# Embedding lookup, ReLU linear attention, then softmax attention over eight blocks

A Trainium2 kernel in raw Bass, and a series of changes to it. Each change is traced through the code, then its result is given.

The kernel handles eight blocks of 256 tokens in two software-pipelined phases. In phase 1, `body(b)` works on three blocks: embedding, projection and first norm for block b + 1, linear attention and second norm for block b, and q, k, v for block b - 1, whose q and k are split into three bf16 parts in `qk_parts` and stored to DRAM by the sync engine. In phase 2, `body(b, u, ...)` finds the score maxima of block b + 1, takes the exponentials of block b and finishes block b - 1, with two copies of most stack and output buffers. The tensor, scalar and vector engines share one PSUM tensor `ps` of eight banks under fixed bank numbers. Order between engines comes from counting semaphores alone: producers post with `then_inc`, consumers wait for counts, most of them built from the block index, and the helper `wait` skips constants that are not positive.

## The inputs

The reference program's inputs, by name, type and shape:

~~~text
x: int32 [8, 256]
L0_tok_embeddings: float32 [8000, 128]
L0_tok_project_kernel: float32 [128, 256]
L0_attn_qkv_weight: float32 [768, 256]
L0_attn_proj_weight: float32 [256, 256]
L0_attn_proj_bias: float32 [256]
L0_ffn_g_info: float32 [12, 2, 256]
L0_ffn_W_qkv: float32 [256, 768]
L0_ffn_W_proj: float32 [256, 256]
L0_ffn_b_proj: float32 [256]
~~~

## The kernel

This version passes the check below. Parts that the changes do not touch are left out, as marked.

~~~python
from contextlib import ExitStack
import concourse.bass as bass
from concourse import mybir
F32 = mybir.dt.float32
BF16 = mybir.dt.bfloat16
I32 = mybir.dt.int32
U32 = mybir.dt.uint32
ALU = mybir.AluOpType
ACT = mybir.ActivationFunctionType
AX = mybir.AxisListType
RMAX = bass.bass_isa.ReduceOp.max
P = 128
LN_EPS = 1e-5
DEN_EPS = 1e-15
BIG = 1e30
def lm_tower(nc, x, embeddings, tok_kernel, attn_qkv_t, attn_proj_t, attn_bias,
             ffn_g, ffn_qkv, ffn_proj, ffn_bias, out):
    NB, S = 8, 256
    assert tuple(x.shape) == (P, NB * S // P)
    C = tok_kernel.shape[1]
    VOCAB = embeddings.shape[0]
    T = S // P
    KC = C // P
    AD = 8
    AH = P // AD
    FD = 16
    FH = C // FD
    HH = FH // 2
    REG = 5
    NQ = S + REG
    PARTS = 3
    Q_PART = (0, 0, 0, 1, 1, 2)
    K_PART = (0, 1, 2, 0, 1, 0)
    ROW_CLASS = FD * len(Q_PART)
    ROW_MAX = ROW_CLASS + 2
    ROWS = ROW_MAX + 2
    NDMA = 2 * len(Q_PART) + 2
    GH = 4
    NG = FH // GH
    UNITS = FH + 2
    WIN = 32
    parts_dram = nc.dram_tensor("qk_parts", [NB, C, 2 * PARTS, S], BF16).ap()
    class_dram = nc.dram_tensor("class_rows", [4, NB * S], BF16).ap()
    max_dram = nc.dram_tensor("max_rows", [NB, 2, FH, NQ], BF16).ap()
    with ExitStack() as ctx:
        def sb(name, shape, dt=F32):
            return ctx.enter_context(nc.sbuf_tensor(name, shape, dt))
        def sem(name):
            return ctx.enter_context(nc.semaphore(name))
        ps = ctx.enter_context(nc.psum_tensor("ps", [P, 8, 512], F32))
# ... lines 51 to 222 left out
        LOADS = 10
        def wait(eng, s, value):
            if not isinstance(value, int) or value > 0:
                eng.wait_ge(s, value)
        carriers = []
        def wait_apart(eng, s, value):
            eng.wait_ge(s, value)
            if not isinstance(value, int):
                carriers.append(s)
                own = slice(len(carriers), len(carriers) + 1)
                if eng is nc.vector:
                    nc.vector.memset(carry_dve[:, own], 0.0)
                else:
                    nc.gpsimd.tensor_tensor(carry_pool[:, own], carry_pool[:, 0:1], carry_pool[:, 0:1], ALU.add)
        def phase1(eng, body):
            body(-1, False, False, True)
            body(0, True, False, True)
            with eng.Fori(1, NB - 1) as b:
                body(b, True, True, True)
            body(NB - 1, True, True, False)
            body(NB, False, True, False)
        def phase2(eng, body):
            body(-1, 1, False, False, True)
            body(0, 0, True, False, True)
            with eng.Fori(0, NB // 2 - 1) as i:
                body(i * 2 + 1, 1, True, True, True)
                body(i * 2 + 2, 0, True, True, True)
            body(NB - 1, 1, True, True, False)
            body(NB, 0, False, True, False)
        block = ctx.enter_context(nc.Block())
        @block.sync
        def _(sp):
# ... lines 255 to 264 left out
            def store_parts(p):
                sp.wait_ge(part2_ready, p + 1)
                sp.dma_start(parts_dram[p].rearrange("(k p) c t -> p k (c t)", p=P),
                             qk_parts[:, :, :, :].rearrange("p (k c) e t -> p k (c e t)", k=KC)
                             ).then_inc(parts_stored, 16)
            with sp.Fori(0, NB) as p:
                store_parts(p)
            def load_stack_parts(b, u, half):
                heads = slice(half * HH, (half + 1) * HH)
                view = parts_dram[b].rearrange("(h d) c t -> d h c t", d=FD)
                for n, (qp, kp) in enumerate(zip(Q_PART, K_PART)):
                    rows = slice(n * FD, (n + 1) * FD)
                    sp.dma_start(q_st[u][rows, heads, 0:S], view[:, heads, qp, :]).then_inc(stack_in[half], 16)
                    sp.dma_start(k_st[u][rows, heads, :], view[:, heads, PARTS + kp, :]).then_inc(stack_in[half], 16)
            def load_stack_classes(b, u, half):
                heads = slice(half * HH, (half + 1) * HH)
                rows = slice(ROW_CLASS, ROW_MAX)
                for st, c in ((q_st, 0), (k_st, 2)):
                    src = class_dram.rearrange("c (b t) -> b c t", b=NB)[b, c:c + 2, :]
                    sp.dma_start(st[u][rows, heads, 0:S],
                                 src.unsqueeze(1).to_broadcast([2, HH, S])).then_inc(stack_in[half], 16)
            def load_stack(b, u, half):
                load_stack_parts(b, u, half)
                load_stack_classes(b, u, half)
            def send_max_rows(b, u, half):
                sp.wait_ge(mrow_ready, 2 * b + half + 1)
                heads = slice(half * HH, (half + 1) * HH)
                sp.dma_start(max_dram[b, :, heads, 0:S].rearrange("c h q -> h c q"),
                             mrow[:, half, :, 0:S]).then_inc(mrow_out, 16)
                for c in range(2):
                    dst = max_dram[b, c, heads, S:NQ].rearrange("(j g) q -> j g q", g=GH)
                    src = mrow[0:HH // GH, half, c, S:S + P].rearrange("j (g w) -> j g w", w=WIN)
                    sp.dma_start(dst, src[:, :, WIN - REG:WIN]).then_inc(mrow_out, 16)
                sp.wait_ge(mrow_out, b * 96 + 48 * (half + 1))
                sp.dma_start(q_st[u][ROW_MAX:ROWS, heads, :], max_dram[b, :, heads, :]).then_inc(mrow_in[half], 16)
            sp.wait_ge(st_const, 6)
            sp.wait_ge(parts_stored, 16)
            for half in range(2):
                load_stack_parts(0, 0, half)
# ... lines 304 to 306 left out
            for half in range(2):
                load_stack_classes(0, 0, half)
            sp.wait_ge(parts_stored, 16 * NB)
            for half in range(2):
                sp.wait_ge(stack_in[half], 16 * NDMA)
                load_stack(1, 1, half)
            def body(b, u, cur, prev, nxt, load):
                if cur:
                    send_max_rows(b, u, 1)
                if load:
                    sp.wait_ge(s2_mm, b * FH + HH)
                    load_stack(b + 2, u, 0)
                if nxt:
                    send_max_rows(b + 1, 1 - u, 0)
                if prev:
                    sp.wait_ge(out_ready, b)
                    sp.dma_start(out[b - 1].rearrange("(t p) c -> p t c", p=P),
                                 fin[1 - u][:, :].rearrange("p (t c) -> p t c", t=T)).then_inc(out_stored, 16)
                if load:
                    sp.wait_ge(s2_mm, b * FH + FH)
                if prev and cur:
                    sp.wait_ge(out_stored, b * 16)
                if load:
                    load_stack(b + 2, u, 1)
            body(-1, 1, False, False, True, False)
            body(0, 0, True, False, True, True)
            with sp.Fori(0, (NB - 4) // 2) as i:
                body(i * 2 + 1, 1, True, True, True, True)
                body(i * 2 + 2, 0, True, True, True, True)
# ... lines 336 to 338 left out
            body(NB, 0, False, True, False, False)
            sp.wait_ge(out_stored, 16 * NB)
        @block.gpsimd
        def _(pool):
# ... lines 343 to 359 left out
            def gather(n):
                if not isinstance(n, int) or n > 0:
                    wait_apart(pool, gathered, n * 16 * T)
                nc.gpsimd.tensor_copy(ids_now[:, :], ids[:, bass.ds(n * T, T)]).then_inc(ids_ready, 1)
                wait(pool, embt_tr, n)
                wait_apart(pool, ids_ready, n + 1)
                for t in range(T):
                    nc.gpsimd.indirect_dma_start(
                        out=emb[:, t, :], out_offset=None, in_=embeddings,
                        in_offset=bass.IndirectOffsetOnAxis(ap=ids_now[:, t:t + 1].bitcast(U32), axis=0),
                    ).then_inc(gathered, 16)
            pool.wait_ge(loaded, 16 * LOADS)
            gather(0)
            def body(b, cur, prev, nxt):
                n, p = b + 1, b - 1
                if nxt:
                    pool.wait_ge(xn1_ready, n + 1)
                    nc.gpsimd.tensor_tensor(
                        h_all[:, n, :].rearrange("p (t c) -> p t c", t=T),
                        h_all[:, n, :].rearrange("p (t c) -> p t c", t=T),
                        b_attn[:, :].unsqueeze(1).to_broadcast([P, T, C]), ALU.add).then_inc(hb_ready, 1)
                if cur and nxt:
                    gather_next(n)
                if prev:
                    pool.wait_ge(part1_ready, p + 1)
                    nc.gpsimd.tensor_tensor(qk_parts[:, :, 2, :], qk_rest[:, :, :], qk_parts[:, :, 1, :],
                                            ALU.subtract).then_inc(part2_ready, 1)
            def gather_next(n):
                gather(n + 1)
# ... lines 389 to 398 left out
            for p in range(NB - 3, NB):
                pool.wait_ge(part1_ready, p + 1)
                nc.gpsimd.tensor_tensor(qk_parts[:, :, 2, :], qk_rest[:, :, :], qk_parts[:, :, 1, :],
                                        ALU.subtract).then_inc(part2_ready, 1)
            pool.wait_ge(ext_ready, 2)
            nc.gpsimd.partition_all_reduce(exta[:, :], ext[:, :], P, RMAX).then_inc(exta_ready, 1)
            def fill(b, u):
                for half in range(2):
                    heads = slice(half * HH, (half + 1) * HH)
                    wait_apart(pool, stack_in[half], b * (16 * NDMA) + 16 * NDMA)
                    nc.gpsimd.tensor_copy(q_st[u][0:ROW_CLASS, heads, S:NQ],
                                          q_st[u][0:ROW_CLASS, heads, 0:REG]).then_inc(qx_ready[half], 1)
                wait(pool, v2_ready, NB)
                if not isinstance(b, int) or b > 1:
                    wait_apart(pool, pv_mm, b * NG - NG)
                nc.gpsimd.tensor_copy(v_st[u][:, :, :, 0:FD],
                                      v_all[:, b, :].rearrange("p (t h d) -> p t h d", t=T, h=FH)
                                      ).then_inc(vst_ready, 1)
                wait(pool, out_ready, b - 1)
                nc.gpsimd.tensor_tensor(
                    resid[u][:, :].rearrange("p (t c) -> p t c", t=T),
# ... lines 420 to 428 left out
        def _(act):
            act.wait_ge(g_sum, 1)
            nc.scalar.activation(gnrm[:, :], ps[:, 0, 0:KC], ACT.Sqrt).then_inc(g_root, 1)
            act.wait_ge(const_dve, 5)
            def body(b, cur, prev, nxt):
                n, p = b + 1, b - 1
                if cur:
                    act.wait_ge(q1_mm, b + 1)
                    nc.scalar.activation(q1_t[:, :, :], ps[:, 3, :].rearrange("p (k t) -> p k t", k=KC),
                                         ACT.Relu).then_inc(q1_ready, 1)
                    act.wait_ge(kv_mm, b * T + 2)
                    nc.scalar.activation(kv[:, 1, :, 0:P], ps[:, 5, :].rearrange("p (k t) -> p k t", k=4),
                                         ACT.Relu).then_inc(kv1_ready, 1)
                if prev:
                    act.wait_ge(xn2t_tr, p + 1)
                    nc.scalar.activation(xn2_t[:, :, :], ps[:, 2, :].rearrange("p (k t) -> p k t", k=KC),
                                         ACT.Copy).then_inc(xn2t_ready, 1)
                if nxt:
                    act.wait_ge(embt_tr, n + 1)
                    nc.scalar.activation(emb_t[:, :], ps[:, 0, 0:S], ACT.Copy).then_inc(embt_ready, 1)
                    act.wait_ge(h_mm, n + 1)
                    nc.scalar.activation(h_all[:, n, :], ps[:, 1, :], ACT.Copy).then_inc(h_saved, 1)
                    act.wait_ge(ln1_var, n + 1)
                    nc.scalar.activation(sd1[:, :], mv1[:, :, 1], ACT.Sqrt, bias=eps_t[:, 0:1]).then_inc(ln1_root, 1)
                if prev:
                    for i in range(2):
                        act.wait_ge(qk2_mm, p * 2 + i + 1)
                        nc.scalar.activation(qkf[:, :, i, :], ps[:, 6 + i, :].rearrange("p (k t) -> p k t", k=KC),
                                             ACT.Copy).then_inc(qkf_ready, 1)
                    act.wait_ge(qkf_ready, p * 2 + 1)
                    nc.scalar.activation(qsq[:, :, :], qkf[:, :, 0, :], ACT.Square).then_inc(qsq_ready, 1)
                    act.wait_ge(v2_mm, p + 1)
                    nc.scalar.activation(v_all[:, p, :], ps[:, 3, :], ACT.Copy).then_inc(v2_ready, 1)
                    act.wait_ge(rest_ready, p + 1)
                    nc.scalar.activation(qk_parts[:, :, 1, :], qk_rest[:, :, :], ACT.Copy).then_inc(part1_ready, 1)
                    act.wait_ge(dots_mm, p + 1)
                    nc.scalar.activation(dots[:, 0:REG], ps[:, 0, REG:2 * REG], ACT.Copy)
                    nc.scalar.activation(dots[:, REG:S], ps[:, 0, REG:S], ACT.Copy).then_inc(dots_ready, 1)
                if cur:
                    act.wait_ge(mixt_tr, b + 1)
                    nc.scalar.activation(mix_t[:, :, :], ps[:, 2, :].rearrange("p (k t) -> p k t", k=KC),
                                         ACT.Copy).then_inc(mixt_ready, 1)
                if prev:
                    act.wait_ge(dott_tr, p + 1)
                    by = ps[:, 5, 0:T * P].rearrange("p (t g c) -> p t g c", t=T, g=4)
                    nc.scalar.activation(nrm[:, :, :, :], by[:, :, 2:4, 0:HH], ACT.Sqrt).then_inc(nrm_ready, 1)
                if nxt:
                    act.wait_ge(xn1t_tr, n + 1)
                    nc.scalar.activation(xn1_t[:, :, :], ps[:, 2, :].rearrange("p (k t) -> p k t", k=KC),
                                         ACT.Copy).then_inc(xn1t_ready, 1)
                if cur:
                    act.wait_ge(ln2_var, b + 1)
                    nc.scalar.activation(sd2[:, :], mv2[:, :, 1], ACT.Sqrt, bias=eps_t[:, 0:1]).then_inc(ln2_root, 1)
            phase1(act, body)
            act.wait_ge(clst_tr, 1)
            nc.scalar.activation(cls_t[:, :], ps[0:4 * NB * T, 7, 0:P], ACT.Copy).then_inc(clst_ready, 1)
            def group_out(b, u, j):
                act.wait_ge(pv_mm, b * NG + j + 1)
                nc.scalar.activation(pv[u][:, j, :], ps[:, 6, 0:NQ], ACT.Copy).then_inc(pv_ready, 1)
            def body(b, u, cur, prev, nxt):
                for h in range(FH):
                    if cur:
                        j = h // GH
                        act.wait_ge(s2_mm, b * FH + h + 1)
                        if h % GH == 0:
                            wait(act, pv_mm, b * NG + j - 1)
                        nc.scalar.activation(ex[j % 2][:, h % GH, :, :],
                                             ps[:, 2 + 2 * (h % 2):4 + 2 * (h % 2), 0:NQ],
                                             ACT.Exp).then_inc(ex_ready, 1)
                    if prev and h == 3:
                        group_out(b - 1, 1 - u, NG - 1)
                    if cur and h in (6, 10, 14):
                        group_out(b, u, (h - 6) // 4)
                    if prev and h == 12:
                        act.wait_ge(attt_tr, b)
                        nc.scalar.activation(att_t[:, :, :], ps[:, 7, :].rearrange("p (k t) -> p k t", k=KC),
                                             ACT.Copy).then_inc(attt_ready, 1)
            phase2(act, body)
        @block.vector
        def _(dve):
# ... lines 509 to 531 left out
                nc.vector.tensor_scalar(g_dot[:, k, :], head_of[:, :], gnrm[:, k:k + 1], None,
                                        ALU.mult).then_inc(g_ready, 1)
            def body(b, cur, prev, nxt):
                n, p = b + 1, b - 1
                if cur:
                    dve.wait_ge(kv_mm, b * T + 1)
                    nc.vector.tensor_scalar(kv[:, 0, :, 0:P], ps[:, 4, :].rearrange("p (k t) -> p k t", k=4),
                                            0.0, None, ALU.max).then_inc(kv0_ready, 1)
                    dve.wait_ge(vk_mm, b + 1)
                    prod = ps[:, 3, 0:KC * (P + 1)].rearrange("p (k c) -> p k c", k=KC)
                    nc.vector.tensor_tensor(
                        vk[:, :, 0:P], prod[:, :, 0:P],
                        blk8[:, :, :].rearrange("p h e -> p (h e)").unsqueeze(1).to_broadcast([P, KC, P]), ALU.mult)
                    nc.vector.tensor_tensor(
                        vk[:, :, P:P + AH], prod[:, :, P:P + 1].to_broadcast([P, KC, AH]),
                        blk8[:, :, 0].unsqueeze(1).to_broadcast([P, KC, AH]), ALU.mult).then_inc(vk_ready, 1)
                if nxt:
                    wait_apart(dve, h_saved, n + 1)
                    hv = h_all[:, n, :].rearrange("p (t c) -> p t c", t=T)
                    for t in range(T):
                        nc.vector.bn_stats(bst1[:, t, :], hv[:, t, :]).then_inc(ln1_stats, 1)
                    wait_apart(dve, ln1_stats, n * T + T)
                    for t in range(T):
                        ins = nc.vector.bn_aggr(mv1[:, t, :], bst1[:, t, :])
                    ins.then_inc(ln1_var, 1)
                    dve.wait_ge(ln1_root, n + 1)
                    nc.vector.reciprocal(rs1[:, :], sd1[:, :]).then_inc(ln1_scale, 1)
                    dve.wait_ge(ln1_scale, n + 1)
                    for t in range(T):
                        ins = nc.vector.tensor_scalar(xn1[:, t, :], hv[:, t, :], mv1[:, t, 0:1], rs1[:, t:t + 1],
                                                      ALU.subtract, ALU.mult)
                    ins.then_inc(xn1_ready, 1)
                if prev:
                    dve.wait_ge(qkf_ready, p * 2 + 2)
                    src = qkf[:, :, :, :].rearrange("p k c t -> p (k c) t")
                    nc.vector.tensor_copy(qk_parts[:, :, 0, :], src).then_inc(part0_ready, 1)
                    dve.wait_ge(part0_ready, p + 1)
                    nc.vector.tensor_tensor(qk_rest[:, :, :], src, qk_parts[:, :, 0, :],
                                            ALU.subtract).then_inc(rest_ready, 1)
                if cur:
                    dve.wait_ge(nd_mm, b + 1)
                    by = ps[:, 4:6, 0:KC * (P + AH)].rearrange("p t (k c) -> p t k c", k=KC)
                    nc.vector.tensor_scalar(den[:, :, :, :], by[:, :, :, P:P + AH], DEN_EPS, None,
                                            ALU.add).then_inc(den_ready, 1)
                    dve.wait_ge(den_ready, b + 1)
                    nc.vector.reciprocal(rden[:, :, :, :], den[:, :, :, :]).then_inc(rden_ready, 1)
                    dve.wait_ge(rden_ready, b + 1)
                    for t in range(T):
                        ins = nc.vector.tensor_tensor(
                            mix[:, t, :, :, :], by[:, t, :, 0:P].rearrange("p k (h e) -> p k h e", h=AH),
                            rden[:, t, :, :].unsqueeze(3).to_broadcast([P, KC, AH, AD]), ALU.mult)
                    ins.then_inc(mix_ready, 1)
                if prev:
                    dve.wait_ge(nrm_ready, p + 1)
                    nc.vector.reciprocal(rnrm[:, :, :, :], nrm[:, :, :, :]).then_inc(rnrm_ready, 1)
                    dve.wait_ge(rnrm_ready, p + 1)
                    sims = ps[:, 5, 0:T * P].rearrange("p (t g c) -> p t g c", t=T, g=4)
                    nc.vector.tensor_tensor(cosb[:, :, :, :], sims[:, :, 0:2, 0:HH], rnrm[:, :, :, :],
                                            ALU.mult).then_inc(cos_ready, 1)
                    dve.wait_ge(cos_ready, p + 1)
                    nc.vector.tensor_reduce(sim_all[:, bass.ds(p * T, T)], cosb[:, :, :, :], axis=AX.XY,
                                            op=ALU.add).then_inc(sim_ready, 1)
                if cur:
                    dve.wait_ge(proj_mm, b + 1)
                    dve.wait_ge(hb_ready, b + 1)
                    nc.vector.tensor_tensor(h_all[:, b, :], ps[:, 4, :], h_all[:, b, :], ALU.add).then_inc(h1_ready, 1)
                    wait_apart(dve, h1_ready, b + 1)
                    h1v = h_all[:, b, :].rearrange("p (t c) -> p t c", t=T)
                    for t in range(T):
                        nc.vector.bn_stats(bst2[:, t, :], h1v[:, t, :]).then_inc(ln2_stats, 1)
                    wait_apart(dve, ln2_stats, b * T + T)
                    for t in range(T):
                        ins = nc.vector.bn_aggr(mv2[:, t, :], bst2[:, t, :])
                    ins.then_inc(ln2_var, 1)
                    dve.wait_ge(ln2_root, b + 1)
                    nc.vector.reciprocal(rs2[:, :], sd2[:, :]).then_inc(ln2_scale, 1)
                    dve.wait_ge(ln2_scale, b + 1)
                    for t in range(T):
                        ins = nc.vector.tensor_scalar(xn2[:, t, :], h1v[:, t, :], mv2[:, t, 0:1], rs2[:, t:t + 1],
                                                      ALU.subtract, ALU.mult)
                    ins.then_inc(xn2_ready, 1)
                if prev:
                    dve.wait_ge(parts_stored, p * 16 + 16)
            phase1(dve, body)
            for u in range(2):
                nc.vector.memset(q_st[u][ROW_CLASS:ROWS, :, :], 1.0).then_inc(st_const, 1)
                nc.vector.memset(k_st[u][ROW_CLASS:ROWS, :, :], 1.0).then_inc(st_const, 1)
                dve.wait_ge(st_const, 3 * u + 2)
                nc.vector.memset(q_st[u][ROW_CLASS:ROW_CLASS + 1, :, S:NQ], 0.0).then_inc(st_const, 1)
                nc.vector.memset(v_st[u][:, :, :, FD:2 * FD], 1.0).then_inc(cls_step, 1)
            dve.wait_ge(sim_ready, NB)
            nc.vector.tensor_reduce(ext[:, 0:1], sim_all[:, :], axis=AX.X, op=ALU.max).then_inc(ext_ready, 1)
            nc.vector.tensor_reduce(ext[:, 1:2], sim_all[:, :], axis=AX.X, op=ALU.min,
# ... lines 625 to 646 left out
            def split_max(b, half):
                dve.wait_ge(mxt_tr, b * 2 + half + 1)
                wait(dve, mrow_out, b * 96 + 48 * half - 48)
                nc.vector.tensor_scalar(mrow[:, half, 0, :], ps[0:HH, 7, 0:3 * P], -1.0, None,
                                        ALU.mult).then_inc(mhi_ready, 1)
                dve.wait_ge(mhi_ready, b * 2 + half + 1)
                nc.vector.scalar_tensor_tensor(out=mrow[:, half, 1, :], in0=ps[0:HH, 7, 0:3 * P], scalar=-1.0,
                                               in1=mrow[:, half, 0, :], op0=ALU.mult,
                                               op1=ALU.subtract).then_inc(mrow_ready, 1)
            def max_of(b, v, half, to):
                dve.wait_ge(s1_mm, b * UNITS + v + 1)
                if v % (HH + 1) == 0:
                    wait(dve, mxt_tr, b * 2 + half - 1)
                nc.vector.tensor_reduce(to, ps[:, v % 2, :].rearrange("p (t q) -> p t q", t=2), axis=AX.X,
                                        op=ALU.max).then_inc(max_ready, 1)
            def normalise(b, what):
                rows, dst, rs = ((P, att[:, 0], rsum), (P, att[:, 1], rsum), (REG, attx[:, :, :], rsumx))[what]
                by = ps[0:rows, 7, :].rearrange("p (h c) -> p h c", h=FH)
                dve.wait_ge(tok_tr, b * 3 + what + 1)
                nc.vector.reciprocal(rs[:, :], by[:, :, FD]).then_inc(rsum_ready, 1)
                dve.wait_ge(rsum_ready, b * 3 + what + 1)
                nc.vector.tensor_tensor(dst, by[:, :, 0:FD], rs[:, :].unsqueeze(2).to_broadcast([rows, FH, FD]),
                                        ALU.mult).then_inc(tok_ready, 1)
            def body(b, u, cur, prev, nxt):
                for h in range(FH):
                    half, hh = h // HH, h % HH
                    if nxt:
                        max_of(b + 1, h + half, half, mx[:, half, hh:hh + HH + 1:HH])
                        if hh == HH - 1:
                            max_of(b + 1, h + half + 1, half, mx[:, half, 2 * HH:2 * HH + 2])
                    if cur and h == 1:
                        split_max(b, 1)
                    if prev and h == 4:
                        normalise(b - 1, 0)
                    if prev and h == 6:
                        normalise(b - 1, 1)
                    if prev and h == 8:
                        normalise(b - 1, 2)
                        dve.wait_ge(tok_ready, b * 3)
                        nc.vector.tensor_tensor(att[0:REG, 0], att[0:REG, 0], attx[:, :, :],
                                                ALU.add).then_inc(reg_sum, 1)
                        dve.wait_ge(reg_sum, b)
                        nc.vector.tensor_scalar(att[0:REG, 0], att[0:REG, 0], 0.5, None,
                                                ALU.mult).then_inc(att_ready, 1)
                    if nxt and h == 10:
                        split_max(b + 1, 0)
                    if prev and h == 13:
                        dve.wait_ge(out_mm, b)
                        dve.wait_ge(resid_ready, b)
                        if not cur and not nxt:
                            dve.wait_ge(out_stored, 16 * (NB - 2))
                        nc.vector.tensor_tensor(fin[1 - u][:, :], ps[:, 7, :], resid[1 - u][:, :],
                                                ALU.add).then_inc(out_ready, 1)
            phase2(dve, body)
        @block.tensor
        def _(pe):
            mm = nc.tensor.matmul
# ... lines 704 to 709 left out
            def to_channels(src, bank):
                for k in range(KC):
                    for t in range(T):
                        ins = nc.tensor.transpose(ps[:, bank, k * S + t * P:k * S + (t + 1) * P],
                                                  src[:, t, k * P:(k + 1) * P], ident[:, :])
                return ins
            def body(b, cur, prev, nxt):
                n, p = b + 1, b - 1
                if cur:
                    pe.wait_ge(xn1t_ready, b + 1)
                    for m in range(KC):
                        for k in range(KC):
                            ins = mm(ps[:, 3, m * S:(m + 1) * S], w_aqkv[:, k, m * P:(m + 1) * P], xn1_t[:, k, :],
                                     start=(k == 0), stop=(k == KC - 1))
                    ins.then_inc(q1_mm, 1)
                    wait(pe, h1_ready, b)
                    for t in range(T):
                        for k in range(KC):
                            ins = mm(ps[:, 4 + t, :], xn1_t[:, k, t * P:(t + 1) * P], w_aqkv[:, k, C:3 * C],
                                     start=(k == 0), stop=(k == KC - 1))
                        ins.then_inc(kv_mm, 1)
                if prev:
                    pe.wait_ge(xn2_ready, p + 1)
                    pe.wait_ge(xn1t_ready, NB if not nxt and not cur else n)
                    to_channels(xn2, 2).then_inc(xn2t_tr, 1)
                if nxt:
                    pe.wait_ge(gathered, n * (16 * T) + 16 * T)
                    for t in range(T):
                        ins = nc.tensor.transpose(ps[:, 0, t * P:(t + 1) * P], emb[:, t, :], ident[:, :])
                    ins.then_inc(embt_tr, 1)
                if cur:
                    pe.wait_ge(kv0_ready, b + 1)
                    pe.wait_ge(kv1_ready, b + 1)
                    pe.wait_ge(q1_ready, b + 1)
                    for k in range(KC):
                        for t in range(T):
                            ins = mm(ps[:, 3, k * (P + 1):(k + 1) * (P + 1)], kv[:, t, k, 0:P], kv[:, t, KC + k, :],
                                     start=(t == 0), stop=(t == T - 1))
                    ins.then_inc(vk_mm, 1)
                if nxt:
                    pe.wait_ge(embt_ready, n + 1)
                    wait(pe, h_saved, n)
                    for t in range(T):
                        ins = mm(ps[:, 1, t * C:(t + 1) * C], emb_t[:, t * P:(t + 1) * P], w_tok[:, :],
                                 start=True, stop=True)
                    ins.then_inc(h_mm, 1)
                if prev:
                    pe.wait_ge(xn2t_ready, p + 1)
                    wait(pe, g_step, 3)
                    for i in range(2):
                        for m in range(KC):
                            for k in range(KC):
                                ins = mm(ps[:, 6 + i, m * S:(m + 1) * S],
                                         w_fqkv[:, k, i * C + m * P:i * C + (m + 1) * P], xn2_t[:, k, :],
                                         start=(k == 0), stop=(k == KC - 1))
                        ins.then_inc(qk2_mm, 1)
                if cur:
                    pe.wait_ge(vk_ready, b + 1)
                    for t in range(T):
                        for k in range(KC):
                            ins = mm(ps[:, 4 + t, k * (P + AH):(k + 1) * (P + AH)], q1_t[:, k, t * P:(t + 1) * P],
                                     vk[:, k, :], start=True, stop=True)
                    ins.then_inc(nd_mm, 1)
                if prev:
                    if cur:
                        pe.wait_ge(vk_ready, b + 1)
                    for t in range(T):
                        for k in range(KC):
                            ins = mm(ps[:, 3, t * C:(t + 1) * C], xn2_t[:, k, t * P:(t + 1) * P],
                                     w_fqkv[:, k, 2 * C:3 * C], start=(k == 0), stop=(k == KC - 1))
                    ins.then_inc(v2_mm, 1)
                    pe.wait_ge(qsq_ready, p + 1)
                    pe.wait_ge(g_ready, KC)
                    for g in range(4):
                        w = g_dot[:, g, :] if g < KC else head_of[:, :]
                        r = qkf[:, g, 0, :] if g < KC else qsq[:, g - KC, :]
                        ins = mm(ps[32 * g:32 * g + 32, 0, 0:S], w, r, start=True, stop=True)
                    ins.then_inc(dots_mm, 1)
                if cur:
                    pe.wait_ge(mix_ready, b + 1)
                    if prev:
                        pe.wait_ge(xn2t_ready, p + 1)
                    to_channels(mix[:, :, :, :, :].rearrange("p t k h e -> p t (k h e)"), 2).then_inc(mixt_tr, 1)
                if prev:
                    pe.wait_ge(dots_ready, p + 1)
                    for t in range(T):
                        ins = nc.tensor.transpose(ps[:, 5, t * P:(t + 1) * P], dots[:, t * P:(t + 1) * P], ident[:, :])
                    ins.then_inc(dott_tr, 1)
                if cur:
                    pe.wait_ge(mixt_ready, b + 1)
                    for t in range(T):
                        for k in range(KC):
                            ins = mm(ps[:, 4, t * C:(t + 1) * C], mix_t[:, k, t * P:(t + 1) * P], w_aproj[:, k, :],
                                     start=(k == 0), stop=(k == KC - 1))
                    ins.then_inc(proj_mm, 1)
                if nxt:
                    pe.wait_ge(xn1_ready, n + 1)
                    to_channels(xn1, 2).then_inc(xn1t_tr, 1)
            phase1(pe, body)
            pe.wait_ge(zsum_ready, 1)
            pe.wait_ge(qkf_ready, 2 * NB)
            mm(ps[:, 7, 0:1], ones[:, :], zsum[:, 1:2], start=True, stop=True).then_inc(zall_mm, 1)
            pe.wait_ge(cls_ready, 1)
            nc.tensor.transpose(ps[0:4 * NB * T, 7, 0:P], cls[:, :, :].rearrange("p c s -> p (c s)"),
                                ident[:, :]).then_inc(clst_tr, 1)
            pe.wait_ge(clst_ready, 1)
            pe.wait_ge(v2_ready, NB)
            pe.wait_ge(dots_ready, NB)
            pe.wait_ge(cos_ready, NB)
            pe.wait_ge(h1_ready, NB)
            def send_max(b, half):
                pe.wait_ge(max_ready, b * UNITS + (HH + 1) * (half + 1))
                for c in range(3):
                    ins = nc.tensor.transpose(ps[0:HH, 7, c * P:(c + 1) * P], mx[:, half, c * HH:(c + 1) * HH],
                                              ident[:, :])
                ins.then_inc(mxt_tr, 1)
            def group(b, u, j):
                pe.wait_ge(ex_ready, b * FH + GH * (j + 1))
                pe.wait_ge(vst_ready, b + 1)
                wait(pe, pv_ready, b * NG + j)
                for t in range(T):
                    for g in range(GH):
                        ins = mm(ps[32 * g:32 * g + 32, 6, 0:NQ], v_st[u][:, t, GH * j + g, :],
                                 ex[j % 2][:, g, t, :], start=(t == 0), stop=(t == T - 1))
                ins.then_inc(pv_mm, 1)
            def to_tokens(u, q0, nq):
                for j in range(NG):
                    ins = nc.tensor.transpose(ps[0:nq, 7, j * P:(j + 1) * P], pv[u][:, j, q0:q0 + nq], ident[:, :])
                ins.then_inc(tok_tr, 1)
            def body(b, u, cur, prev, nxt):
                o = 1 - u
                for h in range(FH):
                    half = h // HH
                    if cur:
                        if h % HH == 0:
                            pe.wait_ge(mrow_in[half], b * 16 + 16)
                        wait(pe, ex_ready, b * FH + h - 1)
                        for t in range(T):
                            ins = mm(ps[:, 2 + 2 * (h % 2) + t, 0:NQ], k_st[u][:, h, t * P:(t + 1) * P],
                                     q_st[u][:, h, :], start=True, stop=True)
                        ins.then_inc(s2_mm, 1)
                    if nxt:
                        v = h + half
                        if h % HH == 0:
                            pe.wait_ge(qx_ready[half], b + 2)
                        wait(pe, max_ready, b * UNITS + UNITS + v - 1)
                        for t in range(T):
                            ins = mm(ps[:, v % 2, t * S:(t + 1) * S], q_st[o][0:ROW_MAX, h, t * P:(t + 1) * P],
                                     k_st[o][0:ROW_MAX, h, :], start=True, stop=True)
                        ins.then_inc(s1_mm, 1)
                        if h % HH == HH - 1:
                            v = v + 1
                            wait(pe, max_ready, b * UNITS + UNITS + v - 1)
                            for j in range(HH // GH):
                                for g in range(GH):
                                    ins = mm(ps[32 * g:32 * g + 32, v % 2, j * S:(j + 1) * S],
                                             q_st[o][0:ROW_MAX, half * HH + j * GH + g, NQ - WIN:NQ],
                                             k_st[o][0:ROW_MAX, half * HH + j * GH + g, :],
                                             start=True, stop=True)
                            ins.then_inc(s1_mm, 1)
                    if cur and h == 1:
                        send_max(b, 1)
                    if prev and h == 2:
                        group(b - 1, o, NG - 1)
                    if prev and h == 4:
                        pe.wait_ge(pv_ready, b * NG)
                        if cur:
                            pe.wait_ge(mrow_ready, b * 2 + 2)
                        else:
                            pe.wait_ge(out_ready, b - 1)
                        to_tokens(o, 0, P)
                    if cur and h == 5:
# ... lines 882 to 896 left out
                    if prev and h == 11:
                        pe.wait_ge(att_ready, b)
                        if nxt:
                            pe.wait_ge(mrow_ready, b * 2 + 3)
                        to_channels(att[:, :, :, :].rearrange("p t h d -> p t (h d)"), 7).then_inc(attt_tr, 1)
                    if prev and h == 13:
                        pe.wait_ge(attt_ready, b)
# ... lines 904 to 911 left out
def kernel(x, L0_tok_embeddings, L0_tok_project_kernel, L0_attn_qkv_weight, L0_attn_proj_weight,
# ... lines 913 to 931 left out
    args = [nc.dram_tensor("in_" + n, a.shape, mb.dt.from_np(a.dtype), kind="ExternalInput").ap()
            for n, a in arrays.items()]
    out = nc.dram_tensor("out", (*x.shape, arrays["tok_kernel"].shape[1]), F32, kind="ExternalOutput").ap()
# ... lines 935 to 938 left out
~~~

## The check

Each version is built for the chip and then run in the instruction-level simulator with its race detector on. The run must end, and the outputs must be finite and agree with the reference within bounds. A version can fail by a data race (a PSUM bank conflict among them), a semaphore race, a deadlock, NaN or inf, wrong values, a read of memory that it has not written, or a refusal by the build. The simulator fills memory that was never written with NaN and refuses most reads of bytes that still belong to an earlier tile.

## Change 1, to the kernel above

~~~diff
--- before.py
+++ after.py
@@ -441,16 +441,22 @@
                                          ACT.Relu).then_inc(kv1_ready, 1)
                 if prev:
                     act.wait_ge(xn2t_tr, p + 1)
+                    wait(act, v2_mm, p)
                     nc.scalar.activation(xn2_t[:, :, :], ps[:, 2, :].rearrange("p (k t) -> p k t", k=KC),
                                          ACT.Copy).then_inc(xn2t_ready, 1)
                 if nxt:
                     act.wait_ge(embt_tr, n + 1)
+                    wait(act, h_mm, n)
                     nc.scalar.activation(emb_t[:, :], ps[:, 0, 0:S], ACT.Copy).then_inc(embt_ready, 1)
                     act.wait_ge(h_mm, n + 1)
                     nc.scalar.activation(h_all[:, n, :], ps[:, 1, :], ACT.Copy).then_inc(h_saved, 1)
                     act.wait_ge(ln1_var, n + 1)
+                    wait(act, ln1_scale, n)
                     nc.scalar.activation(sd1[:, :], mv1[:, :, 1], ACT.Sqrt, bias=eps_t[:, 0:1]).then_inc(ln1_root, 1)
                 if prev:
+                    wait(act, dots_mm, p)
+                    wait(act, part2_ready, p)
+                    wait(act, rest_ready, p)
                     for i in range(2):
                         act.wait_ge(qk2_mm, p * 2 + i + 1)
                         nc.scalar.activation(qkf[:, :, i, :], ps[:, 6 + i, :].rearrange("p (k t) -> p k t", k=KC),
@@ -460,20 +466,25 @@
                     act.wait_ge(v2_mm, p + 1)
                     nc.scalar.activation(v_all[:, p, :], ps[:, 3, :], ACT.Copy).then_inc(v2_ready, 1)
                     act.wait_ge(rest_ready, p + 1)
+                    wait(act, parts_stored, p * 16)
                     nc.scalar.activation(qk_parts[:, :, 1, :], qk_rest[:, :, :], ACT.Copy).then_inc(part1_ready, 1)
                     act.wait_ge(dots_mm, p + 1)
+                    wait(act, dott_tr, p)
                     nc.scalar.activation(dots[:, 0:REG], ps[:, 0, REG:2 * REG], ACT.Copy)
                     nc.scalar.activation(dots[:, REG:S], ps[:, 0, REG:S], ACT.Copy).then_inc(dots_ready, 1)
                 if cur:
                     act.wait_ge(mixt_tr, b + 1)
+                    wait(act, proj_mm, b)
                     nc.scalar.activation(mix_t[:, :, :], ps[:, 2, :].rearrange("p (k t) -> p k t", k=KC),
                                          ACT.Copy).then_inc(mixt_ready, 1)
                 if prev:
                     act.wait_ge(dott_tr, p + 1)
+                    wait(act, rnrm_ready, p)
                     by = ps[:, 5, 0:T * P].rearrange("p (t g c) -> p t g c", t=T, g=4)
                     nc.scalar.activation(nrm[:, :, :, :], by[:, :, 2:4, 0:HH], ACT.Sqrt).then_inc(nrm_ready, 1)
                 if nxt:
                     act.wait_ge(xn1t_tr, n + 1)
+                    wait(act, kv_mm, n * T)
                     nc.scalar.activation(xn1_t[:, :, :], ps[:, 2, :].rearrange("p (k t) -> p k t", k=KC),
                                          ACT.Copy).then_inc(xn1t_ready, 1)
                 if cur:
@@ -563,9 +574,11 @@
                     ins.then_inc(xn1_ready, 1)
                 if prev:
                     dve.wait_ge(qkf_ready, p * 2 + 2)
+                    wait(dve, parts_stored, p * 16)
                     src = qkf[:, :, :, :].rearrange("p k c t -> p (k c) t")
                     nc.vector.tensor_copy(qk_parts[:, :, 0, :], src).then_inc(part0_ready, 1)
                     dve.wait_ge(part0_ready, p + 1)
+                    wait(dve, part2_ready, p)
                     nc.vector.tensor_tensor(qk_rest[:, :, :], src, qk_parts[:, :, 0, :],
                                             ALU.subtract).then_inc(rest_ready, 1)
                 if cur:
@@ -576,6 +589,7 @@
                     dve.wait_ge(den_ready, b + 1)
                     nc.vector.reciprocal(rden[:, :, :, :], den[:, :, :, :]).then_inc(rden_ready, 1)
                     dve.wait_ge(rden_ready, b + 1)
+                    wait(dve, mixt_tr, b)
                     for t in range(T):
                         ins = nc.vector.tensor_tensor(
                             mix[:, t, :, :, :], by[:, t, :, 0:P].rearrange("p k (h e) -> p k h e", h=AH),
@@ -585,6 +599,7 @@
                     dve.wait_ge(nrm_ready, p + 1)
                     nc.vector.reciprocal(rnrm[:, :, :, :], nrm[:, :, :, :]).then_inc(rnrm_ready, 1)
                     dve.wait_ge(rnrm_ready, p + 1)
+                    wait(dve, sim_ready, p)
                     sims = ps[:, 5, 0:T * P].rearrange("p (t g c) -> p t g c", t=T, g=4)
                     nc.vector.tensor_tensor(cosb[:, :, :, :], sims[:, :, 0:2, 0:HH], rnrm[:, :, :, :],
                                             ALU.mult).then_inc(cos_ready, 1)
@@ -599,6 +614,7 @@
                     h1v = h_all[:, b, :].rearrange("p (t c) -> p t c", t=T)
                     for t in range(T):
                         nc.vector.bn_stats(bst2[:, t, :], h1v[:, t, :]).then_inc(ln2_stats, 1)
+                    wait(dve, ln2_root, b)
                     wait_apart(dve, ln2_stats, b * T + T)
                     for t in range(T):
                         ins = nc.vector.bn_aggr(mv2[:, t, :], bst2[:, t, :])
@@ -606,12 +622,11 @@
                     dve.wait_ge(ln2_root, b + 1)
                     nc.vector.reciprocal(rs2[:, :], sd2[:, :]).then_inc(ln2_scale, 1)
                     dve.wait_ge(ln2_scale, b + 1)
+                    wait(dve, xn2t_tr, b)
                     for t in range(T):
                         ins = nc.vector.tensor_scalar(xn2[:, t, :], h1v[:, t, :], mv2[:, t, 0:1], rs2[:, t:t + 1],
                                                       ALU.subtract, ALU.mult)
                     ins.then_inc(xn2_ready, 1)
-                if prev:
-                    dve.wait_ge(parts_stored, p * 16 + 16)
             phase1(dve, body)
             for u in range(2):
                 nc.vector.memset(q_st[u][ROW_CLASS:ROWS, :, :], 1.0).then_inc(st_const, 1)
~~~

The change removes the vector engine's `parts_stored` wait at the end of each phase-1 body that has `prev` and adds waits, most of them on earlier-iteration counts, before buffers are rewritten on the scalar and vector engines. Two things are to be checked: whether every slice of `qk_parts` is rewritten only after `store_parts` has read the previous block, and whether each added wait, such as `part2_ready` before `qkf`, can always be met.

`store_parts(p)` reads all three slices of `qk_parts` once `part2_ready` is `p + 1`, and its completion adds 16 to `parts_stored`. For block p the vector engine meets `wait(dve, parts_stored, p * 16)` before slice 0, the scalar engine meets `rest_ready` `p + 1` and `wait(act, parts_stored, p * 16)` before slice 1, and Pool's slice 2 waits for `part1_ready` `p + 1`. Store p is issued only after slice 2 of block p, so one store is in flight at a time and p * 16 means that stores 0 to p - 1 are complete: 112 in `body(NB)`. The vector engine's added wait on `part2_ready` p likewise holds the `qk_rest` rewrite until Pool has read block p - 1.

`part2_ready` p asks for the subtraction of block p - 1, which waits for `part1_ready` p, posted by the scalar engine one body earlier. Pool's work ahead of it asks for `xn1_ready` and `embt_tr` p + 2, both posted in that earlier body. The other new counts also belong to the earlier body, except two. `kv_mm` `n * T` equals the `b * T + 2` already awaited, and `xn2t_tr` b is posted by transposes ahead of the `proj_mm` matmuls already awaited. Every wait can be met.

Verdict: it passes the check.

Result: the version passed the check.

## Change 2, on top of change 1

~~~diff
--- before.py
+++ after.py
@@ -324,9 +324,6 @@
                                  fin[1 - u][:, :].rearrange("p (t c) -> p t c", t=T)).then_inc(out_stored, 16)
                 if load:
                     sp.wait_ge(s2_mm, b * FH + FH)
-                if prev and cur:
-                    sp.wait_ge(out_stored, b * 16)
-                if load:
                     load_stack(b + 2, u, 1)
             body(-1, 1, False, False, True, False)
             body(0, 0, True, False, True, True)
@@ -434,9 +431,11 @@
                 n, p = b + 1, b - 1
                 if cur:
                     act.wait_ge(q1_mm, b + 1)
+                    wait(act, nd_mm, b)
                     nc.scalar.activation(q1_t[:, :, :], ps[:, 3, :].rearrange("p (k t) -> p k t", k=KC),
                                          ACT.Relu).then_inc(q1_ready, 1)
                     act.wait_ge(kv_mm, b * T + 2)
+                    wait(act, vk_mm, b)
                     nc.scalar.activation(kv[:, 1, :, 0:P], ps[:, 5, :].rearrange("p (k t) -> p k t", k=4),
                                          ACT.Relu).then_inc(kv1_ready, 1)
                 if prev:
@@ -489,12 +488,15 @@
                                          ACT.Copy).then_inc(xn1t_ready, 1)
                 if cur:
                     act.wait_ge(ln2_var, b + 1)
+                    wait(act, ln2_scale, b)
                     nc.scalar.activation(sd2[:, :], mv2[:, :, 1], ACT.Sqrt, bias=eps_t[:, 0:1]).then_inc(ln2_root, 1)
             phase1(act, body)
             act.wait_ge(clst_tr, 1)
             nc.scalar.activation(cls_t[:, :], ps[0:4 * NB * T, 7, 0:P], ACT.Copy).then_inc(clst_ready, 1)
             def group_out(b, u, j):
                 act.wait_ge(pv_mm, b * NG + j + 1)
+                if j == 0:
+                    wait(act, tok_tr, b * 3 - 3)
                 nc.scalar.activation(pv[u][:, j, :], ps[:, 6, 0:NQ], ACT.Copy).then_inc(pv_ready, 1)
             def body(b, u, cur, prev, nxt):
                 for h in range(FH):
@@ -546,9 +548,11 @@
                 n, p = b + 1, b - 1
                 if cur:
                     dve.wait_ge(kv_mm, b * T + 1)
+                    wait(dve, vk_mm, b)
                     nc.vector.tensor_scalar(kv[:, 0, :, 0:P], ps[:, 4, :].rearrange("p (k t) -> p k t", k=4),
                                             0.0, None, ALU.max).then_inc(kv0_ready, 1)
                     dve.wait_ge(vk_mm, b + 1)
+                    wait(dve, nd_mm, b)
                     prod = ps[:, 3, 0:KC * (P + 1)].rearrange("p (k c) -> p k c", k=KC)
                     nc.vector.tensor_tensor(
                         vk[:, :, 0:P], prod[:, :, 0:P],
@@ -561,6 +565,7 @@
                     hv = h_all[:, n, :].rearrange("p (t c) -> p t c", t=T)
                     for t in range(T):
                         nc.vector.bn_stats(bst1[:, t, :], hv[:, t, :]).then_inc(ln1_stats, 1)
+                    wait(dve, ln1_root, n)
                     wait_apart(dve, ln1_stats, n * T + T)
                     for t in range(T):
                         ins = nc.vector.bn_aggr(mv1[:, t, :], bst1[:, t, :])
@@ -568,6 +573,7 @@
                     dve.wait_ge(ln1_root, n + 1)
                     nc.vector.reciprocal(rs1[:, :], sd1[:, :]).then_inc(ln1_scale, 1)
                     dve.wait_ge(ln1_scale, n + 1)
+                    wait(dve, xn1t_tr, n)
                     for t in range(T):
                         ins = nc.vector.tensor_scalar(xn1[:, t, :], hv[:, t, :], mv1[:, t, 0:1], rs1[:, t:t + 1],
                                                       ALU.subtract, ALU.mult)
@@ -680,6 +686,7 @@
                 dve.wait_ge(tok_tr, b * 3 + what + 1)
                 nc.vector.reciprocal(rs[:, :], by[:, :, FD]).then_inc(rsum_ready, 1)
                 dve.wait_ge(rsum_ready, b * 3 + what + 1)
+                wait(dve, attt_tr, b)
                 nc.vector.tensor_tensor(dst, by[:, :, 0:FD], rs[:, :].unsqueeze(2).to_broadcast([rows, FH, FD]),
                                         ALU.mult).then_inc(tok_ready, 1)
             def body(b, u, cur, prev, nxt):
@@ -708,8 +715,7 @@
                     if prev and h == 13:
                         dve.wait_ge(out_mm, b)
                         dve.wait_ge(resid_ready, b)
-                        if not cur and not nxt:
-                            dve.wait_ge(out_stored, 16 * (NB - 2))
+                        wait(dve, out_stored, b * 16 - 16)
                         nc.vector.tensor_tensor(fin[1 - u][:, :], ps[:, 7, :], resid[1 - u][:, :],
                                                 ALU.add).then_inc(out_ready, 1)
             phase2(dve, body)
@@ -732,12 +738,14 @@
                 n, p = b + 1, b - 1
                 if cur:
                     pe.wait_ge(xn1t_ready, b + 1)
+                    wait(pe, v2_ready, b - 1)
                     for m in range(KC):
                         for k in range(KC):
                             ins = mm(ps[:, 3, m * S:(m + 1) * S], w_aqkv[:, k, m * P:(m + 1) * P], xn1_t[:, k, :],
                                      start=(k == 0), stop=(k == KC - 1))
                     ins.then_inc(q1_mm, 1)
                     wait(pe, h1_ready, b)
+                    wait(pe, cos_ready, b - 1)
                     for t in range(T):
                         for k in range(KC):
                             ins = mm(ps[:, 4 + t, :], xn1_t[:, k, t * P:(t + 1) * P], w_aqkv[:, k, C:3 * C],
@@ -749,6 +757,7 @@
                     to_channels(xn2, 2).then_inc(xn2t_tr, 1)
                 if nxt:
                     pe.wait_ge(gathered, n * (16 * T) + 16 * T)
+                    wait(pe, dots_ready, b - 1)
                     for t in range(T):
                         ins = nc.tensor.transpose(ps[:, 0, t * P:(t + 1) * P], emb[:, t, :], ident[:, :])
                     ins.then_inc(embt_tr, 1)
@@ -771,6 +780,7 @@
                 if prev:
                     pe.wait_ge(xn2t_ready, p + 1)
                     wait(pe, g_step, 3)
+                    wait(pe, qkf_ready, p * 2)
                     for i in range(2):
                         for m in range(KC):
                             for k in range(KC):
@@ -883,6 +893,7 @@
                                              start=True, stop=True)
                             ins.then_inc(s1_mm, 1)
                     if cur and h == 1:
+                        wait(pe, out_ready, b - 1)
                         send_max(b, 1)
                     if prev and h == 2:
                         group(b - 1, o, NG - 1)
~~~

The change moves the `out_stored` wait from the sync engine to every `fin` write on the vector engine, and adds reuse waits on three engines. Two things are to be checked: whether each `fin` buffer is rewritten only after its store, with `out_stored` counts unambiguous, and whether the added counts, such as `tok_tr` in `group_out` and `out_ready` before `send_max`, are reachable where they are awaited.

In body b the addition at h 13 writes `fin[1 - u]` for block b - 1. With two buffers, the last reader of that one is the store of block b - 3, which brings `out_stored` to 16(b - 2). The new `wait(dve, out_stored, b * 16 - 16)` asks for stores 0 to b - 2. Store b - 1 needs `out_ready` b, posted by the addition behind that wait, so one store is in flight at a time and counts cannot mix. Store b - 2 needs `out_ready` b - 1 from the body before, so the wait can be met.

`group_out` with j 0 runs at h 6 and asks for `tok_tr` 3b - 3. At h 12 of body b - 1 the scalar engine awaited `attt_tr` b - 1, which stands behind `att_ready`, behind `tok_ready` 3(b - 1), behind that same `tok_tr` count.

`out_ready` b - 1 is posted at h 13 of vector body b - 1. `send_max(b, 1)` already awaits `max_ready` 18b + 18, whose last reduction stands at h 15 of that body. The Trainium skill's PSUM page makes VectorE's queue strict FIFO, so nothing new is demanded. The other added counts are likewise posted in the body before the one that awaits them.

Verdict: it passes the check.

Result: the version passed the check.

## Change 3, to the kernel above

~~~diff
--- before.py
+++ after.py
@@ -599,6 +599,7 @@
                     h1v = h_all[:, b, :].rearrange("p (t c) -> p t c", t=T)
                     for t in range(T):
                         nc.vector.bn_stats(bst2[:, t, :], h1v[:, t, :]).then_inc(ln2_stats, 1)
+                    wait(dve, ln2_root, b)
                     wait_apart(dve, ln2_stats, b * T + T)
                     for t in range(T):
                         ins = nc.vector.bn_aggr(mv2[:, t, :], bst2[:, t, :])
@@ -606,12 +607,11 @@
                     dve.wait_ge(ln2_root, b + 1)
                     nc.vector.reciprocal(rs2[:, :], sd2[:, :]).then_inc(ln2_scale, 1)
                     dve.wait_ge(ln2_scale, b + 1)
+                    wait(dve, xn2t_tr, b)
                     for t in range(T):
                         ins = nc.vector.tensor_scalar(xn2[:, t, :], h1v[:, t, :], mv2[:, t, 0:1], rs2[:, t:t + 1],
                                                       ALU.subtract, ALU.mult)
                     ins.then_inc(xn2_ready, 1)
-                if prev:
-                    dve.wait_ge(parts_stored, p * 16 + 16)
             phase1(dve, body)
             for u in range(2):
                 nc.vector.memset(q_st[u][ROW_CLASS:ROWS, :, :], 1.0).then_inc(st_const, 1)
~~~

The change removes the vector engine's `parts_stored` wait at the end of each phase-1 body that has `prev` and adds waits on `ln2_root` before `mv2` and on `xn2t_tr` before `xn2`. Two things are to be checked: whether `store_parts` has finished reading `qk_parts` before the next block's parts are written, and whether the `part2_ready` subtraction has read `qk_rest` before the vector engine rewrites it.

In body 1 the slices of `qk_parts` are filled for block 0, and Pool's `part2_ready` 1 lets `store_parts(0)` issue a DMA that reads all three and posts `parts_stored` 16 when it completes. In body 2, p is 1 and the vector engine copies block 1 into slice 0. From its first `rest_ready` to that copy it awaits counts such as `nrm_ready`, `proj_mm`, `hb_ready`, `kv_mm`, `vk_mm`, `h_saved`, `ln1_root` and `qkf_ready` 4, and the added `ln2_root` and `xn2t_tr`. Compute engines post all of them, and the store posts none. The deleted line was what tied this queue to `parts_stored`. The copy can overwrite slice 0 while the store still reads it, so block 0 can leave with block 1's values.

`qk_rest` of block 0 is read by the Pool subtraction that posts `part2_ready` 1. The vector engine rewrites it in body 2 behind `part0_ready` 2, and the `hb_ready` 2 it awaited in body 1 is posted before that subtraction. This is a second race. The slice 0 copy precedes it on the vector queue, so the race on `qk_parts` is met first.

Verdict: it fails with a data race.

Result: the version failed with a data race.

~~~text
RaceCondition: Single-core race (core 0)
WRITE(qk_parts_sb) without proper synchronization with prior op READ(qk_parts_sb) that updates parts_stored to 16, but this WRITE only waited on parts_stored >= 0. The prior op is SDMA packets on HWDGE queue of SP (qSPDynamicHW) engines 0,1,2,3,4,5,6,7,8,9,10,11,12,13,14,15 (#10 on engine 0).
Prior Instruction I-74 :  SP DMACopy out=[dt.bfloat16@qk_parts_set:R[SP_tmp_72][[1536, 128], [196608, 2], [1, 1536]], R64[SP_bcreg1_lo:SP_bcreg1_hi]] in=[dt.bfloat16@qk_parts_sb_set:[[3072, 128], [1536, 2], [1, 1536]], R64[SP_bcreg1_lo:SP_bcreg1_hi]] queue=qSPDynamicHW mode=Copy oob_is_err=True cce_op=AluOpType.bypass single_packet=False ant_dge_precooked=True  update:S[parts_stored]+=16
[cut]
~~~

## Change 4, on top of change 2

~~~diff
--- before.py
+++ after.py
@@ -465,25 +465,20 @@
                     act.wait_ge(v2_mm, p + 1)
                     nc.scalar.activation(v_all[:, p, :], ps[:, 3, :], ACT.Copy).then_inc(v2_ready, 1)
                     act.wait_ge(rest_ready, p + 1)
-                    wait(act, parts_stored, p * 16)
                     nc.scalar.activation(qk_parts[:, :, 1, :], qk_rest[:, :, :], ACT.Copy).then_inc(part1_ready, 1)
                     act.wait_ge(dots_mm, p + 1)
-                    wait(act, dott_tr, p)
                     nc.scalar.activation(dots[:, 0:REG], ps[:, 0, REG:2 * REG], ACT.Copy)
                     nc.scalar.activation(dots[:, REG:S], ps[:, 0, REG:S], ACT.Copy).then_inc(dots_ready, 1)
                 if cur:
                     act.wait_ge(mixt_tr, b + 1)
-                    wait(act, proj_mm, b)
                     nc.scalar.activation(mix_t[:, :, :], ps[:, 2, :].rearrange("p (k t) -> p k t", k=KC),
                                          ACT.Copy).then_inc(mixt_ready, 1)
                 if prev:
                     act.wait_ge(dott_tr, p + 1)
-                    wait(act, rnrm_ready, p)
                     by = ps[:, 5, 0:T * P].rearrange("p (t g c) -> p t g c", t=T, g=4)
                     nc.scalar.activation(nrm[:, :, :, :], by[:, :, 2:4, 0:HH], ACT.Sqrt).then_inc(nrm_ready, 1)
                 if nxt:
                     act.wait_ge(xn1t_tr, n + 1)
-                    wait(act, kv_mm, n * T)
                     nc.scalar.activation(xn1_t[:, :, :], ps[:, 2, :].rearrange("p (k t) -> p k t", k=KC),
                                          ACT.Copy).then_inc(xn1t_ready, 1)
                 if cur:
~~~

The change deletes five scalar-engine waits in phase 1, on `parts_stored`, `dott_tr`, `proj_mm`, `rnrm_ready` and `kv_mm`. Two things are to be checked: whether the previous block's store has finished before the scalar engine rewrites `qk_parts[:, :, 1, :]`, and whether the `rnrm` reciprocal has read the previous `nrm` before the `Sqrt` rewrites it, including in the body without `cur`.

Slice 1 of `qk_parts` for block p is written behind `act.wait_ge(rest_ready, p + 1)`. The vector engine posts that count with the `qk_rest` subtraction, which stands behind `wait(dve, parts_stored, p * 16)`, the copy into slice 0 and the waits on `part0_ready` and `part2_ready`. Stores post 16 each and store p cannot start before block p's own slices are written, so p * 16 means that store p - 1 has finished. The scalar engine inherits that order through `rest_ready`.

The old `nrm` is read by the reciprocal in vector body b - 1, which then awaits its own `rnrm_ready`, value p there. Only afterwards can body b post `rest_ready` `p + 1`, which the scalar engine awaits before its `Sqrt`. All of it is under `if prev:`. The body with `prev` but without `cur` is `body(NB)`, with `rnrm_ready` 7 from vector body 7 and `rest_ready` 8.

For the rest, `dots` is covered by the `dott_tr` wait of the previous scalar body, `mix_t` by `mixt_tr` b + 1, whose transposes follow the old `proj_mm` matmuls in tensor order, and `xn1_t` by `kv_mm` `b * T + 2`, the same count as `n * T`.

Verdict: it passes the check.

Result: the version passed the check.

## Change 5, on top of change 2

~~~diff
--- before.py
+++ after.py
@@ -552,7 +552,6 @@
                     nc.vector.tensor_scalar(kv[:, 0, :, 0:P], ps[:, 4, :].rearrange("p (k t) -> p k t", k=4),
                                             0.0, None, ALU.max).then_inc(kv0_ready, 1)
                     dve.wait_ge(vk_mm, b + 1)
-                    wait(dve, nd_mm, b)
                     prod = ps[:, 3, 0:KC * (P + 1)].rearrange("p (k c) -> p k c", k=KC)
                     nc.vector.tensor_tensor(
                         vk[:, :, 0:P], prod[:, :, 0:P],
@@ -565,7 +564,6 @@
                     hv = h_all[:, n, :].rearrange("p (t c) -> p t c", t=T)
                     for t in range(T):
                         nc.vector.bn_stats(bst1[:, t, :], hv[:, t, :]).then_inc(ln1_stats, 1)
-                    wait(dve, ln1_root, n)
                     wait_apart(dve, ln1_stats, n * T + T)
                     for t in range(T):
                         ins = nc.vector.bn_aggr(mv1[:, t, :], bst1[:, t, :])
@@ -573,7 +571,6 @@
                     dve.wait_ge(ln1_root, n + 1)
                     nc.vector.reciprocal(rs1[:, :], sd1[:, :]).then_inc(ln1_scale, 1)
                     dve.wait_ge(ln1_scale, n + 1)
-                    wait(dve, xn1t_tr, n)
                     for t in range(T):
                         ins = nc.vector.tensor_scalar(xn1[:, t, :], hv[:, t, :], mv1[:, t, 0:1], rs1[:, t:t + 1],
                                                       ALU.subtract, ALU.mult)
~~~

The change deletes three vector-engine waits in phase 1, on `nd_mm` before `vk`, on `ln1_root` before `mv1` and on `xn1t_tr` before `xn1`. Two things are to be checked: whether the tensor engine has transposed the previous `xn1` before it is rewritten, in the peeled bodies too, and whether the previous `nd_mm` matmuls have read `vk` before its next write.

`xn1` for block b + 1 is written in vector body b, and its previous contents, block b, are transposed at the end of tensor body b - 1, posting `xn1t_tr` b + 1. The scalar engine awaits that count before copying bank 2 into `xn1_t` and posting `xn1t_ready` b + 1. Tensor body b opens with `pe.wait_ge(xn1t_ready, b + 1)` ahead of the matmuls that post `kv_mm`, and vector body b opens with `dve.wait_ge(kv_mm, b * T + 1)`, ahead of the `xn1` write. In the peeled bodies, `body(-1)` writes `xn1` for the first time, `body(0)` has `cur` and awaits `kv_mm` 1, and `body(NB - 1)` and `body(NB)` have no `nxt`. The transposes have always read first.

`vk` is read by the `nd_mm` matmuls of body b - 1. In that same body the vector engine runs `dve.wait_ge(nd_mm, b + 1)`, whose value there is b, before it forms `den`. Its next `vk` write comes later in its own queue, so the read is complete.

`mv1` follows the same form: the `Sqrt` reading it posts `ln1_root`, awaited in the earlier vector body before `rs1`.

Verdict: it passes the check.

Result: the version passed the check.
